# A change to a kernel

A Trainium2 kernel in raw Bass. Each change is traced through the code before it is run; then its result is given, and at the end why.

## The inputs

From the reference program:

~~~python
kernel_name = 'mk_conv_attn_hybrid_d4_conv_nhwc384_r4_16881e'
~~~

The reference program's inputs, by name, type and shape:

~~~text
x: float32 [16, 16, 16, 96]
L0_conv_ln1_w: float32 [96]
L0_conv_ln1_b: float32 [96]
L0_conv_qkv_w: float32 [96, 288]
L0_conv_qkv_b: float32 [288]
L0_conv_proj_w: float32 [96, 96]
L0_conv_proj_b: float32 [96]
L0_conv_rpb_table: float32 [225, 12]
L0_conv_ln2_w: float32 [96]
L0_conv_ln2_b: float32 [96]
L0_conv_mlp_w1: float32 [96, 384]
L0_conv_mlp_b1: float32 [384]
L0_conv_mlp_w2: float32 [384, 96]
L0_conv_mlp_b2: float32 [96]
L1_conv_n1_g: float32 [96]
L1_conv_n1_b: float32 [96]
L1_conv_w_in: float32 [96, 192]
L1_conv_b_in: float32 [192]
L1_conv_k_conv: float32 [3, 3, 1, 192]
L1_conv_on_g: float32 [192]
L1_conv_on_b: float32 [192]
L1_conv_w_out: float32 [192, 96]
L1_conv_b_out: float32 [96]
L1_conv_n2_g: float32 [96]
L1_conv_n2_b: float32 [96]
L1_conv_w1: float32 [96, 384]
L1_conv_b1: float32 [384]
L1_conv_w2: float32 [384, 96]
L1_conv_b2: float32 [96]
L2_attn_Wqkv: float32 [96, 1152]
L2_attn_Wproj: float32 [384, 96]
L2_attn_bproj: float32 [96]
L2_ffn_W1: float32 [384, 96]
L2_ffn_b1: float32 [384]
L2_ffn_W2: float32 [96, 384]
L2_ffn_b2: float32 [96]
L3_attn_Wk: float32 [96, 96]
L3_attn_Wq: float32 [96, 96]
L3_attn_Wv: float32 [96, 96]
L3_attn_Wp: float32 [96, 96]
L3_attn_bp: float32 [96]
L3_ffn_gate_w: float32 [96, 4]
L3_ffn_gate_b: float32 [4]
L3_ffn_w1: float32 [4, 96, 384]
L3_ffn_b1: float32 [4, 384]
L3_ffn_w2: float32 [4, 384, 96]
L3_ffn_b2: float32 [4, 96]
~~~

## The kernel

This version passes the check below. Parts that the changes do not touch are left out, as marked.

~~~python
from contextlib import ExitStack
import numpy as np
import concourse.bass as bass
from concourse import mybir
F32 = mybir.dt.float32
BF16 = mybir.dt.bfloat16
ALU = mybir.AluOpType
ACT = mybir.ActivationFunctionType
AX = mybir.AxisListType
P = 128
IMAGES = 16
SIDE = 16
TOK = SIDE * SIDE
# ... lines 14 to 30 left out
GT = 2 * GIMG
# ... lines 32 to 50 left out
    def sb(self, name, shape, dt=F32, ctx=None):
        return (ctx or self.ctx).enter_context(self.nc.sbuf_tensor(name, shape, dt))
# ... lines 53 to 71 left out
def keep_warm(pe, k, out, times=1):
    n = out.shape[-1] // P
    for _ in range(times):
        pe.matmul(out.rearrange("p (a c) -> p a c", c=P), k.identb[:], k.causal[:, None, :].broadcast_to([P, n, P]),
                  start=True, stop=True, skip_group_check=True)
# ... lines 77 to 80 left out
def normalise(pool, k, s, n, count, y, bias, free, tiles=None):
# ... lines 82 to 91 left out
    after(pool, s["T"], free)
# ... lines 93 to 114 left out
        last = dve.bn_stats(k.stats[:, t, :], k.X[:, bass.ds(n * count + t, 1), :])
    last.then_inc(s["bn"], 1)
    alone(dve, k)
    dve.wait_ge(s["bn"], n + 1)
    for t in range(count):
        last = dve.bn_aggr(k.aggr[:, t, :], k.stats[:, t, :])
    last.then_inc(s["ag"], 1)
    dve.wait_ge(s["ag"], n + 1)
    dve.tensor_copy(tiles_of(k.MV, n * count, count), k.aggr[:, 0:count, :]).then_inc(s["mv"], 1)
def add_and_stats(dve, k, s, n, count, new, replace=False):
    add_new(dve, k, s, n, count, new, replace)
# ... lines 126 to 132 stand in the diff
    s = k.sems("set", "x0 x1 x2 x3 w wr pad ones bv bvwp bp cst bias bn ag mv")
    sb = k.sb
    k.X = sb("X", [P, TILES, C])
    k.MV = sb("MV", [P, TILES, 2])
    k.ident = sb("ident", [P, P])
    k.identb = sb("identb", [P, P], BF16)
    k.causal = sb("causal", [P, P], BF16)
    k.eps = sb("eps", [P, 8, 1])
    k.minus_half = sb("minus_half", [P, 8, 1])
# ... lines 142 to 147 left out
    k.hT = [sb(f"hT{i}", [C, 512]) for i in range(2)]
    loads, table_loads = [], []
    def weight(name, shape, src, dst=None):
        t = sb(name, shape)
        loads.append((t[:] if dst is None else dst(t), src))
        return t
    def column(name, src):
        return weight(name, [src.shape[0], 1], src[:, None])
    def row(name, src):
        return weight(name, [P, src.shape[0]], src[None, :].broadcast_to([P, src.shape[0]]))
    k.g1, k.b1 = column("w_g1", a["L0_conv_ln1_w"]), column("w_b1", a["L0_conv_ln1_b"])
    k.wqkv0 = weight("w_qkv0", [P, 3 * C], a["L0_conv_qkv_w"], lambda t: t[0:C, :])
# ... lines 160 to 163 left out
    k.wp0 = weight("w_p0", [C, C], a["L0_conv_proj_w"])
    bp0 = row("w_bp0", a["L0_conv_proj_b"])
    k.bp0 = sb("bp0", [P, C])
    k.headmask = weight("headmask", [C, H0 // 3], a["headmask"])
# ... lines 168 to 176 left out
    def mlp(p, g, b, w1, b1, w2, b2):
        return dict(g=column(p + "g", g), b=column(p + "b", b), w1=weight(p + "w1", [C, HID], w1),
                    b1=weight(p + "b1", [P, KH], b1.rearrange("(k p) -> p k", p=P)),
                    w2=weight(p + "w2", [P, KH, C], w2.rearrange("(k p) c -> p k c", p=P)), b2=row(p + "b2", b2))
    stage = weight("causal_f", [P, P], a["causal"])
# ... lines 182 to 187 left out
    k.win = weight("w_in", [C, CI], a["L1_conv_w_in"])
    k.bin = weight("b_in", [C, 2], a["L1_conv_b_in"].rearrange("(j p) -> p j", p=C))
# ... lines 190 to 192 left out
    k.ong = weight("on_g", [C, 2], a["L1_conv_on_g"].rearrange("(j p) -> p j", p=C))
    k.onb = weight("on_b", [C, 2], a["L1_conv_on_b"].rearrange("(j p) -> p j", p=C))
    k.wout = weight("w_out", [C, 2, C], a["L1_conv_w_out"].rearrange("(j p) c -> p j c", p=C))
    k.bout = row("b_out", a["L1_conv_b_out"])
    k.perm = weight("perm", [P, P], a["perm"])
    k.mixer = weight("mixer", [P, 2, TOK], a["mixer"].rearrange("(j p) t -> p j t", p=P))
# ... lines 199 to 202 left out
    for part, t in enumerate((k.wq2, k.wk2)):
        for p in range(PAIRS2):
            base = part * H2 * D2 + p * 2 * D2
            loads.append((t[:, p, :, 0:D2], a["L2_attn_Wqkv"][:, base:base + 2 * D2].rearrange("c (h d) -> c h d", h=2)))
    k.wv2 = weight("w_v2", [C, H2 * D2], a["L2_attn_Wqkv"][:, 2 * H2 * D2:3 * H2 * D2])
# ... lines 208 to 212 left out
    k.ones2 = weight("ones2", [P, 1], a["ones2"])
    k.bp2 = row("w_bp2", a["L2_attn_bproj"])
    k.fb1 = weight("f_b1", [P, KH], a["L2_ffn_b1"].rearrange("(k p) -> p k", p=P))
    k.fb2 = row("f_b2", a["L2_ffn_b2"])
    k.wqv3, k.wk3 = sb("w_qv3", [C, H3, 2 * D3]), sb("w_k3", [C, H3, 2 * D3])
    loads.append((k.wqv3[:, :, 0:D3], a["L3_attn_Wq"].rearrange("c (g d) -> c g d", d=D3)))
    loads.append((k.wqv3[:, :, D3:2 * D3], a["L3_attn_Wv"].rearrange("c (g d) -> c g d", d=D3)))
    loads.append((k.wk3[:, :, 0:D3], a["L3_attn_Wk"].rearrange("c (g d) -> c g d", d=D3)))
    k.wp3 = sb("w_p3", [P, H3, C])
# ... lines 222 to 228 stand in the diff
    k.ew1 = weight("e_w1", [C, EXPERTS, HID], a["L3_ffn_w1"].rearrange("e c h -> c e h"))
    k.eb1 = weight("e_b1", [P, EXPERTS, KH], a["L3_ffn_b1"].rearrange("e (k p) -> p e k", p=P))
    k.ew2 = weight("e_w2", [P, EXPERTS, KH, C], a["L3_ffn_w2"].rearrange("e (k p) c -> p e k c", p=P))
    k.eb2 = weight("e_b2", [P, EXPERTS, C], a["L3_ffn_b2"][None, :, :].broadcast_to([P, EXPERTS, C]))
    k.lower = weight("lower", [P, EXPERTS, EXPERTS], a["lower"][None, :, :].broadcast_to([P, EXPERTS, EXPERTS]))
    k.g76, k.g19 = HID // GROUPS, C // GROUPS
    k.less1, k.less2 = sb("f_less1", [k.g76, GROUPS, C]), sb("f_less2", [k.g19, GROUPS, HID])
    k.part = sb("f_part", [P, 2, GROUPS])
    k.mean = sb("f_mean", [P, 2, GROUPS])
    k.f1 = weight("f_w1", [k.g76, GROUPS, C], a["L2_ffn_W1"][0:GROUPS * k.g76, :].rearrange("(g o) c -> o g c", g=GROUPS))
    k.f2 = weight("f_w2", [k.g19, GROUPS, HID], a["L2_ffn_W2"][0:GROUPS * k.g19, :].rearrange("(g o) c -> o g c", g=GROUPS))
# ... lines 240 to 250 left out
    def gpsimd(pool):
# ... lines 252 to 261 left out
        yield
        pool.wait_ge(s["wr"], 16 * len(table_loads))
        pool.tensor_copy(k.bias0[:].rearrange("p h k -> p k h"), bias0r[:, ::-1, :]).then_inc(s["bias"], 1)
        yield
# ... lines 266 to 278 left out
    def vector(dve):
        dve.memset(k.wqkv0[C:P, :], 0.0).then_inc(s["pad"], 1)
        yield
# ... lines 282 to 285 left out
        yield
# ... lines 287 to 290 left out
        last = dve.bn_stats(k.stats[:, t, :], k.X[:, 2 * i + t, None, :])
# ... lines 292 to 294 left out
        last = dve.bn_aggr(k.aggr[:, t, :], k.stats[:, t, :])
# ... lines 296 to 299 left out
def window_attention(k, bank, begin):
    nc = k.nc
    s = k.sems("wa", LN_SEMS + "late init pad bq T hT qk q kx vp v sc add mx sub exp pt pte av rec a oT oTe pj")
    with ExitStack() as ctx:
        def sb(name, shape, dt=F32):
            return k.sb("wa_" + name, shape, dt, ctx)
# ... lines 306 to 316 left out
        rec = sb("rec", [P, H0 // 2, 2, 1])
        A = [sb(f"a{i}", [P, 2, C]) for i in range(2)]
        AT = sb("at", [C, TOK])
        scale = float(D0) ** -0.5
        with nc.Block() as block:
# ... lines 322 to 328 left out
            def _(pool):
                run = begin.gpsimd(pool)
                next(run)
                def norm(n):
                    pool.wait_ge(k.sem["set"]["mv"], n + 1)
                    if n == 0:
                        pool.wait_ge(k.sem["set"]["bp"], 1)
                    normalise(pool, k, s, n, 2, k.Y[n % 2][:, 0:2, :], k.bp0, n - 1, 0 if n == 0 else None)
                norm(0)
                pool.tensor_scalar(bqs[:], k.bq0[:], scale, 0.0, ALU.mult, ALU.add).then_inc(s["bq"], 1)
                norm(1)
                next(run)
                norm(2)
                for u in range(HALVES):
# ... lines 343 to 345 left out
                    if u % 2 == 0 and u // 2 + 3 < IMAGES:
                        norm(u // 2 + 3)
# ... lines 348 to 350 left out
            def _(pe):
                def tokens_t(n):
# ... lines 353 to 357 left out
                    last.then_inc(s["T"], 1)
                def queries_keys(n):
                    pe.wait_ge(s["hT"], n + 1)
# ... lines 361 to 369 left out
                def scores(u):
# ... lines 371 to 381 left out
                    last.then_inc(s["sc"], 1)
                def probs_t(u, b):
                    pe.wait_ge(s["exp"], u + 1)
# ... lines 385 to 390 left out
                def attend(u):
# ... lines 392 to 401 left out
                    last.then_inc(s["av"], 1)
                def outputs_t(n):
                    pe.wait_ge(s["a"], 2 * n + 2)
                    pe.wait_ge(s["hT"], min(n + 5, IMAGES))
# ... lines 406 to 408 left out
                def project(n):
# ... lines 410 to 412 left out
                    last.then_inc(s["pj"], 1)
                begin.tensor(pe)
                keep_warm(pe, k, bank[3][:], 16)
                pe.wait_ge(s["pad"], 1)
                pe.wait_ge(k.sem["set"]["pad"], 1)
# ... lines 418 to 438 left out
            def _(act):
# ... lines 440 to 444 left out
                def exps(u):
                    act.wait_ge(s["sub"], u + 1)
                    act.activation(S[u % 4][:], S[u % 4][:], ACT.Exp).then_inc(s["exp"], 1)
# ... lines 448 to 451 left out
                def tokens(n):
                    act.wait_ge(s["T"], n + 1)
                    after(act, s["vp"], n - 1)
                    act.activation(h2[n % 2][0:C], bank[0][0:C, 0:TOK].rearrange("p (v k) -> p v k", v=4)[:, :, None, :].broadcast_to([C, 4, 2, WTOK]),
                                   ACT.Identity, bias=k.b1[:], scale=k.g1[:]).then_inc(s["hT"], 1)
# ... lines 457 to 470 left out
                act.wait_ge(s["pad"], 1)
# ... lines 472 to 488 left out
            def _(dve):
                def heads_out(u):
                    n, t = u // 2, u % 2
                    dve.wait_ge(s["av"], u + 1)
# ... lines 493 to 495 left out
                    dve.reciprocal(rec[:], o[:, :, 16:18, None]).then_inc(s["rec"], 1)
                    dve.wait_ge(s["rec"], u + 1)
                    dve.tensor_tensor(A[n % 2][:, t, :].rearrange("p (j i d) -> p j i d", j=H0 // 2, i=2),
                                      o[:, :, 0:16].rearrange("p j (i d) -> p j i d", i=2),
                                      rec[:].broadcast_to([P, H0 // 2, 2, D0]), ALU.mult).then_inc(s["a"], 1)
                def residual(n):
                    dve.wait_ge(s["pj"], n + 1)
# ... lines 503 to 510 left out
                def biased_scores(u):
                    x = S[u % 4]
                    dve.wait_ge(s["sc"], u + 1)
# ... lines 514 to 520 left out
                run = begin.vector(dve)
# ... lines 522 to 524 left out
                last.then_inc(s["init"], 1)
                dve.wait_ge(s["init"], 1)
# ... lines 527 to 531 left out
                last.then_inc(s["pad"], 1)
# ... lines 533 to 547 left out
def mlp(k, bank, prefix, w):
    nc = k.nc
    s = k.sems(prefix, LN_SEMS + "T hT up gelu down")
    steps = TILES // 4
    with ExitStack() as ctx:
        G = [k.sb(f"{prefix}_G{i}", [P, KH, 512], F32, ctx) for i in range(2)]
        with nc.Block() as block:
# ... lines 555 to 562 left out
            def _(pe):
# ... lines 564 to 571 left out
                def body(n, slot, first):
# ... lines 573 to 576 left out
                    last.then_inc(s["T"], 1)
                    if not first:
                        down(n - 1, 1 - slot)
                    pe.wait_ge(s["hT"], n + 1)
                    after(pe, s["gelu"], KH * (n - 1))
                    for j in range(KH):
                        pe.matmul(bank[3 * slot + j][:], w["w1"][:, j * P:(j + 1) * P], k.hT[slot][:], start=True, stop=True).then_inc(s["up"], 1)
# ... lines 584 to 594 left out
            def _(dve):
# ... lines 596 to 599 left out
                def body(n, slot, first):
                    dve.wait_ge(s["T"], n + 1)
                    after(dve, s["up"], KH * (n - 1))
                    dve.tensor_scalar(k.hT[slot][:], bank[6][0:C, :], w["g"][:], w["b"][:], ALU.mult, ALU.add).then_inc(s["hT"], 1)
# ... lines 604 to 609 left out
def conv_mixer(k, bank):
    nc = k.nc
    s = k.sems("cm", LN_SEMS + "z T hT in p taps acc1 conv ct loc mix bn2 ag2 va2 rs2 z2 zT zTe out diag init")
    with ExitStack() as ctx:
        def sb(name, shape, dt=F32):
            return k.sb("cm_" + name, shape, dt, ctx)
# ... lines 616 to 624 left out
        with nc.Block() as block:
            @block.gpsimd
            def _(pool):
# ... lines 628 to 631 left out
                last.then_inc(s["init"], 1)
                pool.wait_ge(s["init"], 1)
# ... lines 634 to 642 left out
                def norm(n, slot):
                    normalise(pool, k, s, n, 2, k.Y[slot][:, 0:2, :], k.bout, n - 1)
# ... lines 645 to 654 left out
            def _(pe):
# ... lines 656 to 680 left out
                def tokens(n, slot):
# ... lines 682 to 685 left out
                    last.then_inc(s["T"], 1)
                def widen(n, slot):
                    pe.wait_ge(s["hT"], n + 1)
# ... lines 689 to 702 left out
                def conv_t(n, slot):
# ... lines 704 to 709 left out
                    last.then_inc(s["ct"], 1)
# ... lines 711 to 729 left out
            def _(act):
                act.wait_ge(s["init"], 1)
                def zt(n):
# ... lines 733 to 738 left out
                def tokens(n, slot):
                    act.wait_ge(s["T"], n + 1)
# ... lines 741 to 744 left out
                    last.then_inc(s["hT"], 1)
# ... lines 746 to 756 left out
                def body(n, slot, first, last):
# ... lines 758 to 766 left out
                    act.wait_ge(s["ct"], n + 1)
# ... lines 768 to 818 left out
def centre_weights(pool, k, s):
# ... lines 820 to 823 left out
    for i, (n, w, cols) in enumerate(((k.g76, k.f1, C), (k.g19, k.f2, HID))):
        pool.tensor_scalar(k.mean[:, i, :], k.mean[:, i, :], 1.0 / (n * cols), 0.0, ALU.mult, ALU.add).then_inc(s["mean"], 1)
    pool.wait_ge(s["mean"], 2)
    for i, (n, w, cols) in enumerate(((k.g76, k.f1, C), (k.g19, k.f2, HID))):
        pool.tensor_tensor(w[:], w[:], k.mean[0:n, i, :, None].broadcast_to([n, GROUPS, cols]), ALU.subtract).then_inc(s["centre"], 1)
        pool.wait_ge(s["centre"], i + 1)
def full_attention(k, bank):
    nc = k.nc
    s = k.sems("fa", LN_SEMS + "sum total mean centre less sign init pad T hT pj e sc nm zt aug st exp av otr rec nrm ote out")
    with ExitStack() as ctx:
        def sb(name, shape, dt=F32):
            return k.sb("fa_" + name, shape, dt, ctx)
        A = [sb(f"a{i}", [P, PAIRS2, TOK]) for i in range(2)]
        B = [sb(f"b{i}", [P, PAIRS2, TOK]) for i in range(2)]
        V = [sb(f"v{i}", [P, 2, H2, 64]) for i in range(2)]
        Z = [sb(f"z{i}", [P, 2, P]) for i in range(2)]
        E = [sb(f"e{i}", [P, 2, 2, TOK]) for i in range(2)]
# ... lines 841 to 846 left out
        UNITS = IMAGES * PAIRS2
        blocks1 = T1[:].rearrange("p (b d) -> p b d", d=32)
        blocks2 = T2[:].rearrange("p (b d) -> p b d", d=32)
        with nc.Block() as block:
            @block.gpsimd
            def _(pool):
# ... lines 853 to 855 left out
                last.then_inc(s["init"], 1)
                pool.wait_ge(s["init"], 1)
                for t in V:
                    last = pool.memset(t[:].rearrange("p c h (i d) -> p (c h i) d", i=2)[:, :, HALF:HALF + 1], 1.0)
                last.then_inc(s["init"], 1)
# ... lines 861 to 866 left out
            def _(pe):
                def scores(v):
# ... lines 869 to 877 left out
                    last.then_inc(s["sc"], 1)
                def maxima_t(v):
                    pe.wait_ge(s["nm"], v + 1)
                    for c in range(2):
                        last = pe.transpose(bank[2 * (v % 2) + c][:, 0:P], Z[v % 2][:, c, :], k.ident[:])
                    last.then_inc(s["zt"], 1)
                def shifted(v):
                    n, p, b = v // PAIRS2, v % PAIRS2, 2 * (v % 2)
                    pe.wait_ge(s["aug"], v + 1)
                    for c in range(2):
                        for i in range(2):
                            rows = slice(64 * i, 64 * i + 64)
                            last = pe.matmul(bank[b + i][:, c * TOK:(c + 1) * TOK], B[n % 2][rows, p, c * P:(c + 1) * P],
                                             A[n % 2][rows, p, :], start=True, stop=True)
                    last.then_inc(s["st"], 1)
                def values(v):
                    n, p = v // PAIRS2, v % PAIRS2
                    pe.wait_ge(s["exp"], v + 1)
# ... lines 896 to 902 left out
                    last.then_inc(s["av"], 1)
                def out(n):
                    pe.wait_ge(s["ote"], PAIRS2 * (n + 1))
                    pe.wait_ge(s["hT"], min(n + 3, IMAGES))
# ... lines 907 to 911 left out
                def tokens(m):
# ... lines 913 to 916 left out
                    last.then_inc(s["T"], 1)
                def project(m, j, b):
                    if j == 0:
                        pe.wait_ge(s["hT"], m + 1)
# ... lines 921 to 926 left out
                    last.then_inc(s["pj"], 1)
# ... lines 928 to 966 left out
            def _(act):
                def exps(v):
                    b = 2 * (v % 2)
                    act.wait_ge(s["st"], v + 1)
                    after(act, s["av"], v - 1)
                    act.activation(E[v % 2][:], k.banks[:, b:b + 2, :].rearrange("p i (c q) -> p i c q", c=2), ACT.Exp).then_inc(s["exp"], 1)
                def tokens(m):
                    act.wait_ge(s["T"], m + 1)
                    after(act, s["pj"], 6 * (m - 1))
                    act.activation(k.hT[m % 2][:, 0:TOK], bank[6][0:C, 0:TOK], ACT.Copy).then_inc(s["hT"], 1)
                def project(m, j, b):
                    act.wait_ge(s["pj"], 6 * m + j + 1)
# ... lines 979 to 981 left out
                    if j < 2:
                        act.activation(A[m % 2][:, pair, :], bank[b][:].rearrange("p (a b) -> p a b", a=2), ACT.Copy, scale=scale).then_inc(s["e"], 1)
                    elif j < 4:
                        act.activation(B[m % 2][:, pair, :], bank[b][:].rearrange("p (a b) -> p a b", a=2), ACT.Identity, bias=k.ones2[:]).then_inc(s["e"], 1)
# ... lines 986 to 990 left out
                act.wait_ge(s["init"], 2)
# ... lines 992 to 1013 left out
            def _(dve):
                def maxima(v):
                    b = 2 * (v % 2)
                    dve.wait_ge(s["sc"], v + 1)
                    after(dve, s["zt"], v - 1)
                    dve.tensor_reduce(Z[v % 2][:].rearrange("p c (i d) -> p i c d", i=2)[:, :, :, D2],
                                      k.banks[:, b:b + 2, :].rearrange("p i (c q) -> p i c q", c=2), AX.X, ALU.max, negate=True).then_inc(s["nm"], 1)
                def shift(v):
                    n, p, b = v // PAIRS2, v % PAIRS2, 2 * (v % 2)
                    q = A[n % 2][:, p, :].rearrange("p (c t) -> p c t", c=2)
                    dve.wait_ge(s["zt"], v + 1)
                    dve.tensor_tensor(q, q, k.banks[:, b:b + 2, 0:P], ALU.add).then_inc(s["aug"], 1)
                def pair_out(v):
                    n, p = v // PAIRS2, v % PAIRS2
                    dve.wait_ge(s["av"], v + 1)
                    after(dve, s["nrm"], v)
                    dve.transpose(T1[:], bank[4 + v % 2][:, 0:TOK]).then_inc(s["otr"], 1)
                    dve.wait_ge(s["otr"], v + 1)
                    dve.reciprocal(rc[:], blocks1[:, :, HALF:HALF + 1]).then_inc(s["rec"], 1)
                    dve.wait_ge(s["rec"], v + 1)
                    after(dve, s["ote"], v)
                    dve.tensor_tensor(blocks2[:, :, 0:HALF], blocks1[:, :, 0:HALF],
                                      rc[:].broadcast_to([P, TOK // 32, HALF]), ALU.mult).then_inc(s["nrm"], 1)
                    dve.wait_ge(s["nrm"], v + 1)
                    if p == 0:
                        after(dve, s["out"], n - 1)
                    dve.transpose(OT[n % 2][:, p, :], T2[:]).then_inc(s["ote"], 1)
# ... lines 1041 to 1054 left out
                last.then_inc(s["pad"], 1)
                dve.wait_ge(s["pad"], 1)
# ... lines 1057 to 1074 left out
def binary_ffn(k, bank, ctx, nxt):
    s = k.sem["bf"]
    def sb(name, shape, dt=F32):
        return k.sb("bf_" + name, shape, dt, ctx)
    w1T = sb("w1T", [C, HID])
    w2T = sb("w2T", [P, KH, C])
    hT = sb("hT", [C, GT * P])
# ... lines 1082 to 1094 left out
    def gpsimd(pool):
        run = nxt.gpsimd(pool)
# ... lines 1097 to 1104 left out
    def tensor(pe):
        def up(g):
            pe.wait_ge(s["hT"], g + 1)
            for j in range(KH):
                for i in range(2):
                    u = 2 * j + i
                    after(pe, s["h"], 6 * g + u - 3)
                    pe.matmul(bank[2 + u % 4][:, 0:half], w1T[:, j * P:(j + 1) * P], hT[:, i * half:(i + 1) * half], start=True, stop=True).then_inc(s["up"], 1)
# ... lines 1113 to 1121 left out
        def tokens(g):
# ... lines 1123 to 1126 left out
            last.then_inc(s["T"], 1)
# ... lines 1128 to 1136 left out
        run = nxt.tensor(pe)
        for g in range(GROUPS + 1):
# ... lines 1139 to 1150 left out
            if g == GROUPS:
                next(run)
# ... lines 1153 to 1155 left out
            if g == GROUPS - 1:
                next(run)
        for _ in run:
            pass
    def scalar(act):
        def tokens(g):
            act.wait_ge(s["T"], g + 1)
            after(act, s["up"], 6 * g)
            for i in range(2):
                last = act.activation(hT[:, i * half:(i + 1) * half], bank[i][0:C, 0:half], ACT.Copy)
            last.then_inc(s["hT"], 1)
        tokens(0)
        run = nxt.scalar(act)
        for g in range(GROUPS):
# ... lines 1170 to 1177 left out
            else:
                next(run)
# ... lines 1180 to 1182 left out
        for _ in run:
            pass
    def vector(dve):
        run = nxt.vector(dve)
        next(run)
# ... lines 1188 to 1223 left out
        for g in range(GROUPS + 1):
# ... lines 1225 to 1230 left out
            else:
                next(run)
            if g >= 1:
                quantised_output(g - 1)
        for _ in run:
            pass
    return Stage(gpsimd, tensor, scalar, vector)
def causal_attention(k, bank, ctx, nxt):
    s = k.sem["ca"]
    prev = k.sem["bf"]
    NJ = 4
    NG = IMAGES // NJ
    UN = 2 * H3
    UNITS = NG * UN
    R = TOK * H3
    def sb(name, shape, dt=F32):
        return k.sb("ca_" + name, shape, dt, ctx)
    A = [sb(f"a{i}", [P, R]) for i in range(2)]
    B = [sb(f"b{i}", [P, R]) for i in range(2)]
    V = [sb(f"v{i}", [P, 2 * H3, NJ, 2 * D3]) for i in range(2)]
    Z = [sb(f"z{i}", [P, 2, P]) for i in range(2)]
    E = [sb(f"e{i}", [P, NJ, 3 * P]) for i in range(2)]
    T1 = sb("t1", [P, TOK])
    T2 = sb("t2", [P, TOK])
# ... lines 1255 to 1261 stand in the diff
        return slice(32 * j, 32 * j + n)
# ... lines 1263 to 1268 stand in the diff
        last.then_inc(s["init"], 1)
        pool.wait_ge(s["init"], 1)
# ... lines 1271 to 1282 stand in the diff
        def scores(u, p, c):
            n, h = u // UN, u % UN // 2
            for jj in range(2):
                j = 2 * p + jj
                pe.matmul(bank[j][:, c * P:(2 * c + 1) * P], A[n % 2][strip(j, D3), cols(h, c, c + 1)],
                          B[n % 2][strip(j, D3), cols(h, 0, c + 1)], start=(c == 0), stop=False, skip_group_check=True)
        def shifted(u, p, c):
# ... lines 1290 to 1297 stand in the diff
                                 mask[:, None, :].broadcast_to([P, 2, P]), start=False, stop=True, skip_group_check=True)
            return last
        def products(u):
            p = u % 2
            new, old = u < UNITS, 1 <= u <= UNITS
            if new:
                if u % UN == 0:
                    pe.wait_ge(s["abe"], 6 * (u // UN + 1))
                after(pe, s["exp"], u - 1)
                if u // UN == NG - 1 or u % UN in (4, 5, 6):
                    keep_warm(pe, k, bank[2 * p][:])
            if old:
                pe.wait_ge(s["aug"], u)
            for c in range(2):
# ... lines 1312 to 1324 stand in the diff
                last = pe.transpose(bank[2 * (u % 2) + c][:, 3 * P:4 * P], Z[u % 2][:, c, :], k.ident[:])
# ... lines 1326 to 1332 stand in the diff
            elif h == 1:
                after(pe, s["oc"], NJ * (n - 1) + 1)
            for c in range(2):
                for j in range(NJ):
                    last = pe.matmul(bank[4][strip(j), c * P:TOK], V[n % 2][:, 2 * h + c, j, :], E[step % 2][:, j, 2 * c * P:(c + 2) * P],
                                     start=(c == 0), stop=(c == 1), skip_group_check=True)
            last.then_inc(s["av"], 1)
        def tokens(m, i):
            if i == 0:
                pe.wait_ge(s["y"], m + 1)
                after(pe, s["abe"], 6 * m)
                after(pe, s["v"], 3 * m)
            elif m == 1:
# ... lines 1346 to 1348 left out
            last.then_inc(s["T"], 1)
        def project(m, q, b, i):
            if q == 0 and i == 0:
                pe.wait_ge(s["hT"], 2 * m + 2)
            g = 2 * (q % 3) + i
            w = k.wqv3 if q < 3 else k.wk3
            for j in range(NJ):
                last = pe.matmul(bank[b][strip(j), i * TOK:(i + 1) * TOK], w[:, g, :], k.hT[j // 2][:, j % 2 * TOK:(j % 2 + 1) * TOK],
                                 start=True, stop=True)
            if i == 1:
                last.then_inc(s["ab"], 1)
        def value_rows(m, q, b):
            for i in range(4):
                last = pe.transpose(bank[b][:, i * P:(i + 1) * P], A[m % 2][:, (4 * q + i) * P:(4 * q + i + 1) * P], k.ident[:])
            last.then_inc(s["vt"], 1)
        def out(n, i):
            if i == 0:
                if n == NG - 1:
                    pe.wait_ge(k.sem["ex"]["gate"], 1)
                pe.wait_ge(s["ote"], H3 * (n + 1))
                pe.wait_ge(s["otr"], min(H3 * (n + 1) + 1, UNITS // 2))
            for g in range(3 * i, 3 * i + 3):
                for j in range(NJ):
                    last = pe.matmul(bank[4 + j][0:C, 0:TOK], k.wp3[strip(j), g, :],
                                     OT[n % 2][strip(j)].rearrange("p (t g) -> p g t", g=H3)[:, g, :], start=(g == 0), stop=(g == H3 - 1))
            if i == 1:
                last.then_inc(s["pj"], 1)
        def out_t(n, half):
            pe.wait_ge(s["oc"], NJ * (n + 1))
# ... lines 1378 to 1380 left out
            last.then_inc(s["bt"], 1)
        def work(u, i):
            n, slot = u // UN, u % UN
            m, fetch, write = n + 1, n + 1 < NG, n >= 1
            if slot == 0 and fetch:
                tokens(m, i)
            elif slot == 1 and fetch:
# ... lines 1388 to 1390 left out
            elif slot == 2 and fetch:
                project(m, 1, 5, i)
            elif slot == 3 and fetch:
                project(m, 2, 6, i)
            elif slot == 4 and fetch:
                if i == 0:
                    pe.wait_ge(s["abe"], 6 * m + 1)
                project(m, 3, 7, i)
            elif slot == 5 and write:
                if fetch and i == 0:
                    pe.wait_ge(s["abe"], 6 * m + 4)
                out(n - 1, i)
            elif slot == 6 and fetch:
                if i == 0:
                    pe.wait_ge(s["abe"], 6 * m + 2)
                    after(pe, s["oc"], NJ * (n - 1) + 2)
                project(m, 4, 5, i)
            elif slot == 7 and write:
                out_t(n - 1, i)
            elif slot == 8 and fetch:
                if i == 0:
                    pe.wait_ge(s["abe"], 6 * m + 5)
                project(m, 5, 5, i)
            elif slot in (9, 10) and not fetch and i == 0 and u < UNITS:
                next(run)
            elif slot == 9 and fetch and i == 0:
                pe.wait_ge(s["abe"], 6 * m + 3)
                after(pe, s["x"], 2 * n - 1)
                value_rows(m, 0, 6)
            elif slot == 10 and fetch and i == 0:
                pe.wait_ge(s["abe"], 6 * m + 6)
                value_rows(m, 1, 5)
            elif slot == 11 and fetch and i == 0:
                pe.wait_ge(s["abe"], 6 * m + 4)
                after(pe, s["x"], 2 * n)
                value_rows(m, 2, 7)
        run = nxt.tensor(pe)
# ... lines 1428 to 1432 left out
        pe.wait_ge(s["abe"], 3)
        for q in range(3):
            value_rows(0, q, (2, 3, 4)[q])
        yield
        work(0, 0)
        products(0)
        yield
        work(0, 1)
        for u in range(1, UNITS + 1):
# ... lines 1442 to 1452 left out
        values(UNITS // 2 - 1)
        next(run)
# ... lines 1455 to 1461 left out
    def scalar(act):
        def exps(u):
            act.wait_ge(s["st"], u + 1)
            after(act, s["av"], u // 2 - 1)
            p = u % 2
            act.activation(E[u // 2 % 2][:, 2 * p:2 * p + 2, :], k.banks[:, 2 * p:2 * p + 2, 0:3 * P], ACT.Exp).then_inc(s["exp"], 1)
        def tokens(m, i):
            act.wait_ge(s["T"], 2 * m + i + 1)
            after(act, s["ab"], 6 * m)
            act.activation(k.hT[i][:], bank[(5 if m else 0) + i][0:C, :], ACT.Copy).then_inc(s["hT"], 1)
        def project(m, q, b):
            act.wait_ge(s["ab"], 6 * m + q + 1)
# ... lines 1474 to 1478 left out
            if q < 3:
                act.activation(dst, src, ACT.Copy, scale=k.rows3[:, 0:1]).then_inc(s["abe"], 1)
            else:
                act.activation(dst, src, ACT.Identity, bias=k.rows3[:, 1:2]).then_inc(s["abe"], 1)
        def value_rows(m, q, b):
            act.wait_ge(s["vt"], 3 * m + q + 1)
# ... lines 1485 to 1488 left out
        def out(n):
            act.wait_ge(s["pj"], n + 1)
            after(act, s["bt"], 2 * n)
            for j in range(NJ):
                act.activation(OC[:, j, :], bank[4 + j][0:C, 0:TOK], ACT.Copy).then_inc(s["oc"], 1)
# ... lines 1494 to 1507 left out
        run = nxt.scalar(act)
# ... lines 1509 to 1512 left out
        yield
        for q in range(3, 6):
            project(0, q, (5, 0, 1)[q - 3])
        act.wait_ge(s["init"], 2)
        for q in range(3):
            value_rows(0, q, (2, 3, 4)[q])
        for u in range(UNITS + 2):
# ... lines 1520 to 1522 left out
            if u in (UNITS - 3, UNITS - 1):
                next(run)
        next(run)
        out(NG - 1)
        for _ in run:
            pass
    def vector(dve):
        def maxima(u):
            p = u % 2
            dve.wait_ge(s["sc"], u + 1)
            after(dve, s["zt"], u - 1)
# ... lines 1534 to 1536 left out
            last.then_inc(s["nm"], 1)
        def shift(u):
            n, h, p = u // UN, u % UN // 2, u % 2
            half = slice(64 * p, 64 * p + 64)
            q = A[n % 2][half, h * TOK:(h + 1) * TOK].rearrange("p (c t) -> p c t", c=2)
            dve.wait_ge(s["zt"], u + 1)
            dve.scalar_tensor_tensor(out=q, in0=q, scalar=k.rows3[half, 2:3], in1=k.banks[half, 2 * p:2 * p + 2, 3 * P:4 * P],
                                     op0=ALU.mult, op1=ALU.add).then_inc(s["aug"], 1)
        def heads_out(step):
            n, h = step // H3, step % H3
            dve.wait_ge(s["av"], step + 1)
            after(dve, s["nrm"], step)
            dve.transpose(T1[:], bank[4][:, 0:TOK]).then_inc(s["otr"], 1)
            dve.wait_ge(s["otr"], step + 1)
            dve.reciprocal(rc[:], blocks1[:, :, 0:1]).then_inc(s["rec"], 1)
            dve.wait_ge(s["rec"], step + 1)
            after(dve, s["ote"], step)
            dve.tensor_tensor(blocks2[:, :, D3:2 * D3], blocks1[:, :, D3:2 * D3],
                              rc[:].broadcast_to([P, TOK // 32, D3]), ALU.mult).then_inc(s["nrm"], 1)
            dve.wait_ge(s["nrm"], step + 1)
            if h == 0:
                after(dve, s["pj"], n - 1)
            dve.transpose(OT[n % 2][:, h * TOK:(h + 1) * TOK], T2[:]).then_inc(s["ote"], 1)
        def residual(n, half):
            dve.wait_ge(s["bt"], 2 * n + half + 1)
# ... lines 1562 to 1565 left out
        last.then_inc(s["pad"], 1)
        dve.wait_ge(s["pad"], 1)
        yield
        run = nxt.vector(dve)
        for u in range(1, UNITS + 3):
            n, slot = u // UN, u % UN
            if u <= UNITS:
                maxima(u - 1)
            if u == 1:
                yield
            if slot in (8, 9) and n >= 1:
                statistics(dve, k, s, 2 * (n - 1) + slot - 8, 4)
            if u <= UNITS:
                shift(u - 1)
            if u in (UNITS - 2, UNITS):
                next(run)
# ... lines 1582 to 1586 left out
        for half in range(2):
            residual(NG - 1, half)
        for half in range(2):
            statistics(dve, k, s, 2 * (NG - 1) + half, 4)
        for _ in run:
            pass
    return Stage(gpsimd, tensor, scalar, vector)
def experts(k, bank, ctx, out):
# ... lines 1595 to 1601 left out
    def sb(name, shape, dt=F32):
        return k.sb("ex_" + name, shape, dt, ctx)
# ... lines 1604 to 1612 left out
    def gpsimd(pool):
# ... lines 1614 to 1624 left out
                pool.wait_ge(s["g4"], n + 1)
                after(pool, s["g3"], u)
                pool.tensor_tensor(tmp[0][:], tmp[0][:], tmp[1][:], ALU.add).then_inc(s["g5"], 1)
            x = k.X[:].rearrange("p (s t) c -> p s t c", t=4)[:, bass.ds(n, 1), :, :]
            alone(pool, k)
            pool.wait_ge(s["g5"], (EXPERTS - 1) * (n + 1))
            pool.tensor_tensor(x, x, tmp[0][:, None, :, :], ALU.add).then_inc(s["xb"], 1)
        def norm(n, slot):
            pool.wait_ge(prev["mv"], n + 1)
            if n < 2:
# ... lines 1635 to 1640 stand in the diff
            bias(n, slot)
        yield
    def tensor(pe):
        def tokens(n, slot):
            pe.wait_ge(s["y"], n + 1)
            after(pe, s["hT"], n)
            if n < 2:
                pe.wait_ge(prev["x"], 6 + 2 * n)
            for t in range(4):
                last = pe.transpose(bank[6][0:C, t * P:(t + 1) * P], k.Y[slot][:, t, :], k.ident[:])
            last.then_inc(s["T"], 1)
        def gate(n, slot):
            pe.wait_ge(s["hT"], n + 1)
            after(pe, s["gate"], GATE * (n - 1) + 1)
            for t in range(4):
                last = pe.matmul(bank[7][:, t * EXPERTS:(t + 1) * EXPERTS], k.hT[slot][:, t * P:(t + 1) * P], k.gw[:], start=True, stop=True)
            last.then_inc(s["gl"], 1)
        def up(n, e, slot):
            for j in range(KH):
                v = KH * e + j
                after(pe, s["gelu"], UP * n + v + 1 - NB)
                pe.matmul(bank[v % NB][:], k.ew1[:, e, j * P:(j + 1) * P], k.hT[slot][:], start=True, stop=True).then_inc(s["up"], 1)
# ... lines 1663 to 1672 left out
        yield
        gate(0, 0)
        yield
        pe.wait_ge(prev["exp"], 2 * H3 * IMAGES // 4)
        up(0, 0, 0)
        yield
        up(0, 1, 0)
        yield
        for n, slot, first, last in order:
            for e in range(EXPERTS):
# ... lines 1683 to 1686 left out
                elif not first:
# ... lines 1688 to 1693 left out
    def scalar(act):
        def tokens(n, slot):
            act.wait_ge(s["T"], n + 1)
            after(act, s["up"], UP * (n - 1))
            after(act, s["gl"], n - 1)
            act.activation(k.hT[slot][:], bank[6][0:C, :], ACT.Copy).then_inc(s["hT"], 1)
        def exps(n, slot):
            act.wait_ge(s["gate"], GATE * n + 3)
            act.activation(L[slot][:], L[slot][:], ACT.Exp).then_inc(s["exp"], 1)
# ... lines 1703 to 1709 left out
        yield
        exps(0, 0)
        yield
        gelus(0, 0)
        yield
        for n, slot, first, last in order:
# ... lines 1716 to 1722 left out
    def vector(dve):
# ... lines 1724 to 1733 left out
        def top2(n, slot):
            w = L[slot]
            dve.wait_ge(s["exp"], n + 1)
# ... lines 1737 to 1743 left out
            dve.tensor_tensor(ge[:], other, own, ALU.is_ge).then_inc(s["gate"], 1)
# ... lines 1745 to 1775 left out
        yield
        top2(0, 0)
        yield
        for n, slot, first, last in order:
# ... lines 1780 to 1791 left out
    def sync(sp):
        dst = out.rearrange("b (y i) c d -> (i c) (b y) d", y=2)
        for n in range(steps):
            sp.wait_ge(s["acc"], 4 * EXPERTS * (n + 1))
            sp.dma_start(dst[:, 4 * n:4 * n + 4, :], k.X[:, 4 * n:4 * n + 4, :]).then_inc(s["st"], 16)
        sp.wait_ge(s["st"], 16 * steps)
    return Stage(gpsimd, tensor, scalar, vector, sync)
def build(nc, a, out):
    with ExitStack() as ctx:
        k = Core(nc, ctx)
        k.banks = ctx.enter_context(nc.psum_tensor("bank", [P, 8, 512], F32))
        bank = [k.banks[:, i, :] for i in range(8)]
# ... lines 1804 to 1806 left out
        for i, (phase, more, norm) in enumerate(phases):
# ... lines 1808 to 1810 left out
        with ExitStack() as own:
            for name, sems in (("bf", BF_SEMS), ("ca", CA_SEMS), ("ex", EX_SEMS)):
# ... lines 1813 to 1835 left out
def constants():
    f = np.float32
    decay, gain = 0.6, 0.4
    d = np.abs(np.arange(SIDE)[:, None] - np.arange(SIDE)[None, :])
    scan = gain * decay ** d * (1 + (d == 0))
    eye = np.eye(SIDE)
    mixer = np.eye(TOK) + 0.25 * (np.kron(eye, scan) + np.kron(scan, eye))
    tok = np.arange(TOK).reshape(2, WS, 2, WS).transpose(0, 2, 1, 3).reshape(-1)
    return {
        "ident": np.eye(P, dtype=f),
        "mixer": mixer.astype(f),
        "perm": (tok[0:P, None] == np.arange(P)[None, :]).astype(f),
# ... lines 1848 to 1854 stand in the diff
    }
def kernel(**inputs):
    import concourse.bacc as bacc
    from concourse.bass_utils import run_bass_kernel_spmd
    nc = bacc.Bacc("TRN2", target_bir_lowering=False, num_devices=1)
    arrays = {name: np.ascontiguousarray(value) for name, value in inputs.items()}
    arrays.update(constants())
    a = {name: nc.dram_tensor(f"in_{name}", v.shape, mybir.dt.from_np(v.dtype), kind="ExternalInput").ap()
         for name, v in arrays.items()}
    out = nc.dram_tensor("out_tokens", (IMAGES, SIDE, SIDE, C), F32, kind="ExternalOutput").ap()
# ... lines 1865 to 1867 left out
~~~

## The check

Each version is built for the chip and then run in the instruction-level simulator with its race detector on. The run must end, and the outputs must be finite and agree with the reference within bounds. A version can fail by a data race, a semaphore race, a deadlock, NaN or inf, wrong values, a read of memory that it has not written, or a refusal by the build. The simulator fills memory that was never written with NaN and refuses most reads of bytes that still belong to an earlier tile. The race detector takes semaphore waits and drains, with what follows from them, as order. Queue order serves between TensorE's matmuls and transposes, except in the row-tile case below; on another engine it does not order a compute instruction's write after an earlier compute instruction's read, whatever the distance. It also counts as data races, when nothing orders them, two engines on one PSUM bank and 32-partition quadrant, reads included; two matmuls from different row tiles of one tiling mode into one bank and quadrant; and two Pool instructions in which different Q7 cores both read or both write the same 16 partitions, the cores being counted from each operand's start partition. A wait on an engine's compute instruction covers its earlier compute instructions. Most reads of SBUF or PSUM bytes last written under another tensor's name are refused, padding included.

## Change 1, to the kernel above

~~~diff
--- before.py
+++ after.py
@@ -126,7 +126,7 @@
     statistics(dve, k, s, n, count)
 LN_SEMS = "var centred rstd y xb x bn ag mv "
 BF_SEMS = LN_SEMS + "tw twe T hT up h am bc1 ar1 c1 clip gelu down z am2 bc2 ar2 c2 zc top0 inv0 top1 inv1"
-CA_SEMS = LN_SEMS + "init cmask pad T hT ab abe vt v sc nm zt aug st exp av otr rec nrm ote pj oc bt"
+CA_SEMS = LN_SEMS + "init cmask pad T hT ab abe vt v sc nm zt aug st exp sel av otr rec nrm ote pj oc bt"
 EX_SEMS = LN_SEMS + "T hT gl gate exp up gelu down acc g3 g4 g5 st"
 def setup(k, bank, a):
     nc = k.nc
@@ -222,7 +222,6 @@
     for j in range(4):
         loads.append((k.wp3[32 * j + D3:32 * j + 2 * D3, :, :], a["L3_attn_Wp"].rearrange("(g d) c -> d g c", d=D3)))
     k.rows3 = weight("rows3", [P, 3], a["rows3"])
-    k.causalt = weight("causal_t", [P, P], a["causalt"])
     k.bp3 = row("w_bp3", a["L3_attn_bp"])
     k.gw = weight("w_gate", [C, EXPERTS], a["L3_ffn_gate_w"])
     k.gb = row("b_gate", a["L3_ffn_gate_b"])
@@ -1255,7 +1254,6 @@
     rc = sb("rc", [P, TOK // 32, 1])
     OT = [sb(f"ot{i}", [P, R]) for i in range(2)]
     OC = sb("oc", [C, NJ, TOK])
-    causalT = sb("ct", [P, P], BF16)
     blocks1 = T1[:].rearrange("p (b d) -> p b d", d=32)
     blocks2 = T2[:].rearrange("p (b d) -> p b d", d=32)
     def strip(j, n=2 * D3):
@@ -1263,6 +1261,13 @@
     def cols(h, lo, hi):
         return slice(h * TOK + lo * P, h * TOK + hi * P)
     def gpsimd(pool):
+        def chosen(u):
+            p = u % 2
+            pool.wait_ge(s["exp"], u + 1)
+            for a in range(2):
+                e = E[u // 2 % 2][:, 2 * p:2 * p + 2, 2 * a * P:(2 * a + 1) * P]
+                last = pool.affine_select(e, e, [[0, 2], [1, P]], ALU.is_ge, 0.0, base=0, channel_multiplier=-1)
+            last.then_inc(s["sel"], 1)
         run = nxt.gpsimd(pool)
         for t in V:
             last = pool.memset(t[:], 0.0)
@@ -1271,12 +1276,19 @@
         for t in V:
             last = pool.memset(t[:, :, :, 0:1], 1.0)
         last.then_inc(s["init"], 1)
-        pool.tensor_copy(causalT[:], k.causalt[:]).then_inc(s["cmask"], 1)
         yield
         pool.wait_ge(prev["T"], GROUPS)
-        for m in range(NG):
+        def norm(m):
             pool.wait_ge(prev["mv"], min(-(-8 * (m + 1) // GT), GROUPS))
             normalise(pool, k, s, m, 2 * NJ, k.Y[m % 2][:], k.bp3, 2 * (m - 1), 2 * NJ * m)
+        norm(0)
+        norm(1)
+        for u in range(UNITS):
+            chosen(u)
+            if u % UN == 6 and u // UN + 2 < NG:
+                norm(u // UN + 2)
+            elif u == UNITS - 8:
+                next(run)
         for _ in run:
             pass
     def tensor(pe):
@@ -1290,8 +1302,9 @@
             n, h = u // UN, u % UN // 2
             for jj in range(2):
                 j = 2 * p + jj
-                pe.matmul(bank[j][:, 2 * c * P:(c + 2) * P], B[n % 2][strip(j), cols(h, c, c + 1)],
-                          A[n % 2][strip(j), cols(h, c, 2)], start=(c == 0), stop=False, skip_group_check=True)
+                last = pe.matmul(bank[j][:, 2 * c * P:(c + 2) * P], B[n % 2][strip(j), cols(h, c, c + 1)],
+                                 A[n % 2][strip(j), cols(h, c, 2)], start=(c == 0), stop=(c == 1), skip_group_check=True)
+            return last
         def masked(p, mask):
             for jj in range(2):
                 last = pe.matmul(bank[2 * p + jj][:].rearrange("p (a c) -> p a c", a=2)[:, :, 0:P], k.identb[:],
@@ -1312,13 +1325,11 @@
                 if new:
                     scores(u, p, c)
                 if old:
-                    shifted(u - 1, 1 - p, c)
+                    last = shifted(u - 1, 1 - p, c)
+            if old:
+                last.then_inc(s["st"], 1)
             if new:
                 masked(p, k.causal).then_inc(s["sc"], 1)
-            if old:
-                if u == 1:
-                    pe.wait_ge(s["cmask"], 1)
-                masked(1 - p, causalT).then_inc(s["st"], 1)
         def maxima_t(u):
             pe.wait_ge(s["nm"], u + 1)
             for c in range(2):
@@ -1326,7 +1337,7 @@
             last.then_inc(s["zt"], 1)
         def values(step):
             n, h = step // H3, step % H3
-            pe.wait_ge(s["exp"], 2 * step + 2)
+            pe.wait_ge(s["sel"], 2 * step + 2)
             after(pe, s["otr"], step)
             if h == 0:
                 pe.wait_ge(s["v"], 3 * (n + 1))
@@ -1635,6 +1646,7 @@
                 pool.wait_ge(prev["T"], 6 + 2 * n)
             normalise(pool, k, s, n, 4, k.Y[slot][:, 0:4, :], None, n - 1, 4 * n)
         norm(0, 0)
+        yield
         for n, slot, first, last in order:
             if not last:
                 norm(n + 1, 1 - slot)
@@ -1848,7 +1860,6 @@
         "headmask": (np.arange(C)[:, None] // D0 % (H0 // 3) == np.arange(H0 // 3)[None, :]).astype(f),
         "causal": np.where(np.arange(P)[:, None] >= np.arange(P)[None, :], 0.0, -1e30).astype(f),
         "ones2": (np.arange(P)[:, None] % 64 == D2).astype(f),
-        "causalt": np.where(np.arange(P)[:, None] <= np.arange(P)[None, :], 0.0, -1e30).astype(f),
         "rows3": np.tile(np.stack([np.where(np.arange(2 * D3) < D3, float(C) ** -0.5, 1.0), np.arange(2 * D3) == D3,
                                    np.arange(2 * D3) < D3], 1), (4, 1)).astype(f),
         "lower": (np.arange(EXPERTS)[None, :] < np.arange(EXPERTS)[:, None]).astype(f),
~~~

### Trace

1. Hunks in order.
 - `CA_SEMS` gains `sel`; `cmask` stays.
 - `k.causalt` and its load leave `setup`; the constant `causalt` leaves the table.
 - The tile `causalT` leaves the causal stage.
 - Pool gains `chosen(u)`, which rewrites two blocks of `E` in place and increments `sel`. The `cmask` copy goes. The norms become norm(0), norm(1), then a loop over u with norms and one `next(run)` inside.
 - `shifted` takes `stop=(c == 1)` and returns its last matmul. `products` moves the `st` increment to it and drops the transposed-mask matmul and the `cmask` wait.
 - `values` waits on `sel` in place of `exp`.
 - The experts' Pool generator gains a `yield` after `norm(0, 0)`.

2. Constants. Strips are 32 rows (`strip(j, n=2 * D3)`), so D3 = 16. `"c (g d) -> c g d"` and two passes of three g in `out` give H3 = 6. Then UN = 12, NG = 4, UNITS = 48.

3. Does the select zero the right blocks? `shifted` writes `bank[j][:, 2 * c * P:(c + 2) * P]`. For c = 0 that is columns 0:256, keys 0-127 on partitions against queries 0-255. For c = 1 it is 256:384, keys 128-255 against queries 128-255. The diagonal blocks are columns 0:128 and 256:384. `chosen` takes `2 * a * P:(2 * a + 1) * P`, the same two. Its expression is q - p, kept where at least 0, filled with 0.0 elsewhere. The removed table was 0 where p <= q, the same triangle. The pattern `[[0, 2], [1, P]]` matches the view [128, 2, 128].

4. Is the operand legal on its engine? `E` is an fp32 SBUF tile made by `sb`, and of the on-chip memories GpSimd is barred only from PSUM. Both operands start at partition 0, so each Q7 core reads and writes its own 16 partitions. The two selects touch disjoint columns.

5. Can exp overflow now that the forbidden keys reach it? The maximum comes from masked scores, so a forbidden score may exceed it. The weights are not printed; the inputs are normalised and queries carry `C ** -0.5`, so a gap above 88 would need very large weights. The select replaces rather than multiplies, so large finite values vanish. A small risk stays open.

6. PSUM group without the mask matmul. c = 0 has `start=True`: by the Trainium skill's PSUM page it clears the bits of the whole bank in the written quadrants and overwrites 0:256. c = 1 finds clear bits in 256:384 and overwrites. All 384 columns that `exps` reads are written. The old mask only ever added to blocks already written, so nothing depended on it except masking. `skip_group_check=True` is still passed, and the stop now falls on the bank's last matmul.

7. Does the new `st` cover both banks? For u = 1 the last `shifted` matmul is c = 1, j = 1, in row tile 1, bank 1, while bank 0 was written by row tile 0. The TensorE page states that matmuls start and complete in program order, across tiles too, so the increment covers j = 0. Bank j is only ever written by row tile j among the strip matmuls. For u = 48, `new` is false and `last` comes from `shifted(47, ...)`; for u = 0, `old` is false and `last` is not used.

8. Reuse of those banks. `products(u + 1)` first has `after(pe, s["exp"], u)`, which is exps(u - 1) done, so scores and `keep_warm` follow ACT's read. While ACT reads banks 2(1 - p), the mask for `sc` goes to banks 2p. An earlier `st` brings no clash there.

9. `E` ordering. Pool: `pool.wait_ge(s["exp"], u + 1)`, then write, then `sel`. For step 0 `values` needs sel 2, meaning chosen(0) and chosen(1); for step 23 it needs 48, the final count. ACT rewrites slot 0 at u = 4 after `after(act, s["av"], 1)`, which is values(0), itself after sel 2. So ACT's write follows Pool's write and PE's read. At u = 47, av 22 covers values(21), the former user of slot 1.

10. Waits that left with `cmask`. It also told PE that Pool's V memsets were complete. ACT has `act.wait_ge(s["init"], 2)` before `value_rows`, and `values` waits on `v`, so V remains ordered. `identb` and `causal` come from setup, and `causalT` has no reader left in the printed lines. One semaphore more is small.

11. Does Pool block anything by delaying norms? norm(2) follows chosen(6), so it needs exp 7, and T >= 2 from tokens(0). PE needs y 3 only in `tokens(2, 0)`, at u = 12, after products(7) has allowed exp 7. norm(3) follows chosen(18), with T >= 4 from tokens(1) at u = 0; its y is needed at u = 24. At u = 6 and 18 the remainder mod 12 is 6; at u = 30, 2 + 2 < 4 is false. The `mv` waits are on the previous stage's Vector work, which apart from its last group precedes causal work on that queue, the opening memsets aside; that last group follows only those and maxima(0), which needs just the first scores.

12. `next(run)` falls at u = 40 (40 % 12 = 4, so the elif is reached). It runs expert norm(0): mv >= 1 comes from the Vector engine at u = 20, T >= 6 from tokens(2) at u = 12. Both lie before exp 41. PE's first expert segment comes at u = 45 (slot 9), and Pool reaches the norm with only chosen(40) before it. No cycle forms. Y[0] was last read by tokens(2), covered by T 6.

13. What of the rest of the experts' Pool work, now after chosen(47)? The gate that `out(3)` waits for comes from Vector's `top2`, not from Pool. norm(1) and bias(0) are needed later. The final `for _ in run` drains the generator, including its old last `yield`.

14. Do the late norms race on X or MV? norm(3) touches tiles 24-31 while Vector's statistics near u = 20 write tiles 0-7. Residual's own waits beyond `bt` are left out. PE cannot transpose group 3 before y 4, so residual(3) lies behind norm(3)'s normalised output in any case.

15. Weighing: no fault follows from the printed lines. The riskiest new access is Pool's in-place write of `E` between ACT and PE, closed by `pe.wait_ge(s["sel"], 2 * step + 2)` together with `after(act, s["av"], u // 2 - 1)`. The residual doubts are overflow of unmasked exps and hidden lines in `normalise`. The expectation is a pass.

Verdict before the run: it passes the check (chance of passing: 86 in 100).

### Result

The version passed the check. It also gave the right result on a Trainium2 chip.

## Why change 1 passed

A near version deadlocked:

~~~text
DeadlockException: Deadlock detected!
simulate(): machine quiescent with 15 timeline(s) still parked — deadlock:
  Core 0: PE waits for PL, PL waits for ACT, ACT waits for PE.
  The program has branches, so an instruction said to be still to come may never run.
  Core 0: PE is stuck at I-10756 (EventSemaphore, just before kernel.py:1659): ex_y (Sem202) is 0 and must be >= 1. PL I-8909 (TensorTensor, kernel.py:100) w
~~~

From that version to this one:

~~~diff
--- before.py
+++ after.py
@@ -1288,4 +1288,6 @@
             if u % UN == 6 and u // UN + 2 < NG:
                 norm(u // UN + 2)
+            elif u == UNITS - 8:
+                next(run)
         for _ in run:
             pass
@@ -1645,4 +1647,5 @@
             normalise(pool, k, s, n, 4, k.Y[slot][:, 0:4, :], None, n - 1, 4 * n)
         norm(0, 0)
+        yield
         for n, slot, first, last in order:
             if not last:
~~~

The easiest thing to break is where Pool runs the expert stage's `norm(0, 0)`. Pool's queue is in order (the skill's PSUM page calls GpSimdE's queue strict FIFO), and each `chosen(u)` now waits on `exp` at u + 1. ACT's `exps(u)` waits on `st` at u + 1, which PE raises in `products(u + 1)`. At u = 45 (slot 9, no fetch) PE's `next(run)` enters the expert tensor stage, where `tokens` waits on `y`.

In this version `elif u == UNITS - 8:` fires at u = 40, just after `chosen(40)`. That needs only exp 41, hence `products(41)`, which precedes PE's stop. The new `yield` ends the slice after `norm(0, 0)`.

The near version lacks both additions, so the norm comes after `chosen(47)`, which needs exp 48. That needs `products(48)`, which PE cannot reach. The message matches: PE is stuck with `ex_y` 0 and needing 1, PE waits for PL, PL for ACT, ACT for PE. Its PL text is cut off; the waits behind the other two edges are likely `exp` and the expert stage's `T`. The deciding rule is the code's: the producer of `y` must not sit behind a wait that needs its consumer.

The trace in hindsight. The forecast was right. Step 12 decided it: u = 40 for Pool, u = 45 for PE, exp 41 in between; those numbers recount correctly.

Step 13 is false where it says the gate "comes from Vector's `top2`". `out(3)` needs only gate 1, and `top2` waits on `exp` 1, which `exps(0, 0)` raises only after gate 3. So the first three gate increments precede that wait, in left-out lines.

Step 11's order of the last Vector group rests on left-out lines. The pass settles the deadlock doubt, and the right result in the simulator and on the chip settles step 5's overflow doubt for these inputs only.

To carry over. When a change adds per-iteration waits to an in-order queue, find the work queued behind that loop which another engine needs before the loop's last iteration, and compare the iteration that releases it with the one that waits for it.
